# A change to a kernel

A Trainium2 kernel in raw Bass. Each change is traced through the code before it is run; then its result is given, and at the end why.

## The inputs

From the reference program:

~~~python
kernel_name = 'mk_seq_postln_d1_jaxref_r8_f21b35'
~~~

The reference program's inputs, by name, type and shape:

~~~text
L0_attn_x: float32 [8, 512, 128]
L0_attn_Wq: float32 [128, 128]
L0_attn_bq: float32 [128]
L0_attn_Wk: float32 [128, 128]
L0_attn_bk: float32 [128]
L0_attn_Wv: float32 [128, 128]
L0_attn_bv: float32 [128]
L0_attn_Wo: float32 [128, 128]
L0_attn_bo: float32 [128]
L0_ffn_wf: float32 [128, 128]
L0_ffn_uf: float32 [128, 128]
L0_ffn_bf: float32 [128]
L0_ffn_wi: float32 [128, 128]
L0_ffn_ui: float32 [128, 128]
L0_ffn_bi: float32 [128]
L0_ffn_wc: float32 [128, 128]
L0_ffn_uc: float32 [128, 128]
L0_ffn_bc: float32 [128]
L0_ffn_wo: float32 [128, 128]
L0_ffn_uo: float32 [128, 128]
L0_ffn_bo: float32 [128]
L0_ffn_in_c: float32 [128]
~~~

## The kernel

This version passes the check below. Parts that the changes do not touch are left out, as marked.

~~~python
from contextlib import ExitStack
import concourse.bass as bass
from concourse import mybir
ALU = mybir.AluOpType
ACT = mybir.ActivationFunctionType
F32 = mybir.dt.float32
F32R = mybir.dt.float32r
T = 8
N = 512
D = 128
C = N // D
DZ = D + 1
H = C // 2
STEPS = [(0, 0, C), (1, 0, C), (2, 0, C), (3, 0, C), (4, 0, H), (5, 0, H), (4, H, C), (6, 0, H),
         (7, 0, H), (5, H, C), (6, H, C), (7, H, C)]
FULL_PERIODS = 6
UNITS = [(0, 2, 0), (2, 2, 0), (4, 2, 0), (6, 2, 0), (0, 2, H), (2, 2, H), (4, 2, H), (6, 1, H), (7, 1, H)]
DVE_NORM = [1, 1, 2, 2, 2, 3, 0, 2, 2]
IN_PSUM = (6, 7, 8)
SHARED_LN = (0, 6)
BIAS_BY_PE = 4
DIRECT = (0, 4)
PRELOADED = (5, 6, 7, 8)
LN_EPS = 1e-5
Z_EPS = 1e-6
WK_T, WQ_T = range(2)
WV, WO_T = range(2)
GATES = 3
BQ, BF, BI, BC, C0, BV = range(6)
COLS = 6
BK_ROW, BOUT_ROW = range(2)
HIGH, LOW, ONE = 0, 32, 64
WARM_UP = 8
def build(nc, x, xt, w_kq, w_vo_in, w_gate, w_out, rows, att_row, out):
    with ExitStack() as ctx:
        def sb(name, shape, dt=F32):
            return ctx.enter_context(nc.sbuf_tensor(name, shape, dt))
        def bank(name):
            return ctx.enter_context(nc.psum_tensor(name, [D, N], F32))
        def sem(name):
            return ctx.enter_context(nc.semaphore(name))
# ... lines 42 to 53 left out
        minus_half = sb("minus_half", [D, C])
        minus_one = sb("minus_one", [D, 1])
        half_b = sb("half_b", [D, 2])
        s0 = sb("s0", [D, 1])
        first_b = sb("first_b", [D, GATES])
        wgate_hi = sb("wgate_hi", [D, 2 * GATES, D], F32R)
        wgate_lo = sb("wgate_lo", [D, 2 * GATES, D], F32R)
        uo_half = sb("uo_half", [D, D])
        bv_wide = sb("bv_wide", [D, D])
        w_vo = sb("w_vo", [D, D])
        bias_z = sb("bias_z", [D, DZ])
        eps_z = sb("eps_z", [D, DZ])
        row_hi = sb("row_hi", [LOW + 1, 2, D], F32R)
        row_parts = sb("row_parts", [D, 2, D], F32R)
        table = sb("table", [D, 1])
        ident_r = sb("ident_r", [D, D], F32R)
        g_hi = sb("g_hi", [D, H * D], F32R)
        g_lo = sb("g_lo", [D, H * D], F32R)
        k_exp = sb("k_exp", [D, 2, C, D])
        k_rows = sb("k_rows", [D, 2, C, D])
        q_exp = sb("q_exp", [D, 2, N])
        q_relu = sb("q_relu", [D, 2, N])
        q_cols = sb("q_cols", [D, 2, C, D])
        k_pair = sb("k_pair", [D, 2, D])
        k_sum = sb("k_sum", [D, 2, D])
        xk = sb("xk", [D, 2, D])
        kvo = sb("kvo", [D, 2, DZ])
        z_inv = sb("z_inv", [D, 2, C])
        x1 = sb("x1", [D, T, C, D])
        stats = sb("stats", [D, 2 * T, C, 3])
        minus_mean = sb("minus_mean", [D, T, C])
        var_eps = sb("var_eps", [D, 2 * T, C])
        rstd = sb("rstd", [D, 2 * T, C])
        shift = sb("shift", [D, T, C])
        x1_cols = sb("x1_cols", [D, T, C, D])
        x1_hi = sb("x1_hi", [D, T, N], F32R)
        x1_lo = sb("x1_lo", [D, T, N], F32R)
        th_f = sb("th_f", [D, N])
        th_i = sb("th_i", [D, N])
        th_c = sb("th_c", [D, N])
        keep = sb("keep", [D, N])
        new = sb("new", [D, N])
        s = sb("s", [D, 2, C, D])
        s_hi = sb("s_hi", [D, 2, N], F32R)
        s_lo = sb("s_lo", [D, 2, N], F32R)
        ps_k, ps_q = bank("ps_k"), bank("ps_q")
        ps_f, ps_i, ps_c = bank("ps_f"), bank("ps_i"), bank("ps_c")
        ps_x1 = bank("ps_x1")
        ps_ctx = ctx.enter_context(nc.psum_tensor("ps_ctx", [D, 2, N], F32))
        ctx_view = ps_ctx[:, :, 0:2 * DZ].rearrange("p b (c d) -> p b c d", d=DZ)
        g_bank = [ps_i[:, 0:H * D], ps_i[:, 0:H * D]]
        unit_bank = [ps_q[:], ps_f[:], ps_c[:], ps_x1[:], ps_q[:], ps_f[:], ps_c[:], ps_ctx[:, 0, H * D:],
                     ps_ctx[:, 1, H * D:]]
        gate_bank = [[ps_f, ps_i, ps_c], [ps_ctx[:, 0], ps_ctx[:, 1], ps_k]]
        kq_in, vo_in, gate_in, out_in = sem("kq_in"), sem("vo_in"), sem("gate_in"), sem("out_in")
        row_in, batt_in, bk_in = sem("row_in"), sem("batt_in"), sem("bk_in")
        x_rows_in = [sem(f"x_rows_in{t}") for t in range(T)]
        x_cols_in = [sem(f"x_cols_in{t}") for t in range(T)]
        ident_ok, ones_ok, minus_one_ok, pool_c = sem("ident_ok"), sem("ones_ok"), sem("minus_one_ok"), sem("pool_c")
        vecs_ok, rows_ok, eps_z_ok, dve_c = sem("vecs_ok"), sem("rows_ok"), sem("eps_z_ok"), sem("dve_c")
        s0_ok, halved_ok, uo_ok = sem("s0_ok"), sem("halved_ok"), sem("uo_ok")
        split_hi, split_lo, split_s_lo = sem("split_hi"), sem("split_lo"), sem("split_s_lo")
        setup_mm, bias_z_ok, w_vo_ok, first_b_ok = sem("setup_mm"), sem("bias_z_ok"), sem("w_vo_ok"), sem("first_b_ok")
        k_mm, k_exp_ok, k_ok = sem("k_mm"), sem("k_exp_ok"), sem("k_ok")
        bk_ok, k_bias_ok = sem("bk_ok"), sem("k_bias_ok")
        q_mm, q_exp_ok, q_relu_ok, q_ok = sem("q_mm"), sem("q_exp_ok"), sem("q_relu_ok"), sem("q_ok")
        k_pair_ok, k_sum_ok, xk_mm, xk_ok = sem("k_pair_ok"), sem("k_sum_ok"), sem("xk_mm"), sem("xk_ok")
        kvo_mm, kvo_ok = sem("kvo_mm"), sem("kvo_ok")
        ctx_mm, z_ok, y_ok = sem("ctx_mm"), sem("z_ok"), sem("y_ok")
        y_small_ok = sem("y_small_ok")
        st_ok, var_ok, var2_ok, rstd_ok, x1_ok = sem("st_ok"), sem("var_ok"), sem("var2_ok"), sem("rstd_ok"), sem("x1_ok")
        minus_mean_ok, shift_ok = sem("minus_mean_ok"), sem("shift_ok")
        minus_mean1_ok, shift1_ok, x1_act_ok = sem("minus_mean1_ok"), sem("shift1_ok"), sem("x1_act_ok")
        x1t_mm, x1c_ok, x1hi_ok, x1lo_ok = sem("x1t_mm"), sem("x1c_ok"), sem("x1hi_ok"), sem("x1lo_ok")
        f_mm, i_mm, c_mm = sem("f_mm"), sem("i_mm"), sem("c_mm")
        f_ok, i_ok, c_ok = sem("f_ok"), sem("i_ok"), sem("c_ok")
        keep_ok, new_ok, s_ok = sem("keep_ok"), sem("new_ok"), sem("s_ok")
        shi_ok = [sem(f"shi_ok{k}") for k in range(len(STEPS))]
        slo_ok = [sem(f"slo_ok{k}") for k in range(len(STEPS))]
        psum_w_mm = sem("psum_w_mm")
        out_mm, h_ok, w_ok, y2_ok, stored = sem("out_mm"), sem("h_ok"), sem("w_ok"), sem("y2_ok"), sem("stored")
        y2_act_ok = sem("y2_act_ok")
        g_pre_ok = sem("g_pre_ok")
        ident_r_ok, g_mm, g_hi_ok, g_lo_ok = sem("ident_r_ok"), sem("g_mm"), sem("g_hi_ok"), sem("g_lo_ok")
        block = ctx.enter_context(nc.Block())
        def small(a):
            return ps_k[:, 0:DZ] if a == T - 1 else ps_ctx[:, 1, 2 * DZ:3 * DZ]
        def ctx_of(b, half):
            if b < T - 1:
                return ctx_view[:, half]
            tile = ps_q[:, 0:2 * DZ] if half else ps_k[:, DZ:3 * DZ]
            return tile.rearrange("p (c d) -> p c d", d=DZ)
        def second_half(k):
            return STEPS[k][1] == H
        def before_in_bank(k):
            return max((j for j in range(k) if second_half(j) == second_half(k)), default=None)
        def dve_chunks(b):
            return range(H) if b in SHARED_LN else range(C)
        def x1_done(b, c):
            return sum(len(dve_chunks(j)) for j in range(b)) + c + 1
        def x1_low_done(t, c1):
            return t + 2 if t == T - 1 and c1 == C else t + 1
        def mean_of(n, c):
            return stats[:, n, c, 1:2]
        def rows_of(dram, t):
            return dram[t].rearrange("(p c) d -> p c d", c=C)
        def columns(k):
            _, c0, c1 = STEPS[k]
            return slice(c0 * D, c1 * D)
        def step_before(k):
            t, c0, _ = STEPS[k]
            return max(j for j in range(k) if STEPS[j][0] == t - 1 and STEPS[j][1] <= c0 < STEPS[j][2])
        def state(t):
            return s[:, t % 2].rearrange("p c d -> p (c d)")
        def blocks(u):
            t0, nt, c0 = UNITS[u]
            return [(t, c) for t in range(t0, t0 + nt) for c in (c0, c0 + 1)]
        def part_of(tile, u, t_first=0):
            t0, nt, c0 = UNITS[u]
            return tile[:, t_first + t0:t_first + t0 + nt, c0:c0 + H]
        def periods():
            for n in range(FULL_PERIODS):
                yield n + 1, n, n - 1 if n >= 1 else None, n - 2 if n >= 2 else None
        def sum_of(u):
            nt = UNITS[u][1]
            if u in IN_PSUM:
                return unit_bank[u][:, 0:nt * H * D].rearrange("p (t c d) -> p t c d", c=H, d=D)
            return part_of(x1, u)
        def act_norms(units):
            return sum(len(blocks(u)) - DVE_NORM[u] for u in range(units))
        @block.sync
        def _(sp):
            sp.dma_start(x_cols[:, 0], xt[0]).then_inc(x_cols_in[0], 16)
            sp.dma_start(row[:], rows.partition_broadcast(LOW + 1)).then_inc(row_in, 16)
            sp.dma_start(x_rows[:, 0], rows_of(x, 0)).then_inc(x_rows_in[0], 16)
            for t in range(1, T):
                sp.dma_start(x_cols[:, t], xt[t]).then_inc(x_cols_in[t], 16)
                sp.dma_start(x_rows[:, t], rows_of(x, t)).then_inc(x_rows_in[t], 16)
                if t == 1:
                    sp.dma_start(wgate[:], w_gate).then_inc(gate_in, 16)
                    sp.dma_start(bk_wide[:], rows[BK_ROW].partition_broadcast(D)).then_inc(bk_in, 16)
                if t == 3:
                    sp.dma_start(wout[:], w_out).then_inc(out_in, 16)
            for u, (t0, nt, c0) in enumerate(UNITS):
                sp.wait_ge(y2_ok, sum(DVE_NORM[:u + 1]))
                sp.wait_ge(y2_act_ok, act_norms(u + 1))
                sp.dma_start(out[t0:t0 + nt].rearrange("t (p c) d -> p t c d", c=C)[:, :, c0:c0 + H],
                             part_of(x1, u)).then_inc(stored, 16)
            sp.wait_ge(stored, 16 * len(UNITS))
        @block.gpsimd
        def _(pool):
            nc.gpsimd.memset(minus_one[:], -1.0).then_inc(minus_one_ok, 1)
            nc.gpsimd.memset(ident[:], 0.0).then_inc(pool_c, 1)
            nc.gpsimd.memset(minus_half[:], -0.5).then_inc(pool_c, 1)
            pool.wait_ge(pool_c, 2)
            nc.gpsimd.affine_select(out=ident[:], in_=ident[:], compare_op=ALU.not_equal, fill=1.0, base=0,
                                    pattern=[[-1, D]], channel_multiplier=1).then_inc(ident_ok, 1)
            def key_sums(a):
                pool.wait_ge(k_ok, a + 1)
                if a >= 1:
                    pool.wait_ge(k_sum_ok, a)
                nc.gpsimd.tensor_tensor(k_pair[:], k_rows[:, a % 2, 0:C // 2], k_rows[:, a % 2, C // 2:C],
                                        ALU.add).then_inc(k_pair_ok, 1)
                pool.wait_ge(k_pair_ok, a + 1)
                if a >= 2:
                    pool.wait_ge(kvo_mm, a - 1)
                nc.gpsimd.tensor_tensor(k_sum[:, a % 2], k_pair[:, 0], k_pair[:, 1], ALU.add).then_inc(k_sum_ok, 1)
            def reciprocal_root(b):
                pool.wait_ge(var_ok, b + 1)
                nc.gpsimd.tensor_tensor(rstd[:, b], var_eps[:, b], minus_half[:], ALU.pow).then_inc(rstd_ok, 1)
            def first_shift(b):
                pool.wait_ge(minus_mean1_ok, SHARED_LN.index(b) + 1)
                pool.wait_ge(rstd_ok, b + 1)
                nc.gpsimd.tensor_tensor(shift[:, b, H:C], minus_mean[:, b, H:C], rstd[:, b, H:C],
                                        ALU.mult).then_inc(shift1_ok, 1)
            def key_bias():
                pool.wait_ge(bk_in, 16)
                nc.gpsimd.tensor_scalar(bk_wide[:], bk_wide[:], 1.0, None, ALU.add).then_inc(bk_ok, 1)
            def second_variance(u):
                t0, nt, c0 = UNITS[u]
                pool.wait_ge(st_ok, T + u + 1)
                nc.gpsimd.tensor_scalar(part_of(var_eps, u, T), stats[:, T + t0:T + t0 + nt, c0:c0 + H, 2], 1.0 / D,
                                        LN_EPS, ALU.mult, ALU.add).then_inc(var2_ok, 1)
            def second_root(u):
                pool.wait_ge(var2_ok, u + 1)
                nt = UNITS[u][1]
                nc.gpsimd.tensor_tensor(part_of(rstd, u, T), part_of(var_eps, u, T),
                                        minus_half[:, 0:nt * H].rearrange("p (t c) -> p t c", c=H),
                                        ALU.pow).then_inc(rstd_ok, 1)
            def second_shift(u):
                t0, nt, c0 = UNITS[u]
                nc.gpsimd.tensor_scalar(part_of(minus_mean, u), stats[:, T + t0:T + t0 + nt, c0:c0 + H, 1], -1.0, None,
                                        ALU.mult).then_inc(minus_mean_ok, 1)
                pool.wait_ge(minus_mean_ok, u + 1)
                pool.wait_ge(rstd_ok, T + u + 1)
                nc.gpsimd.tensor_tensor(part_of(shift, u), part_of(minus_mean, u), part_of(rstd, u, T),
                                        ALU.mult).then_inc(shift_ok, 1)
            def state_low(k):
                pool.wait_ge(shi_ok[k], 1)
                t, part = STEPS[k][0], columns(k)
                nc.gpsimd.tensor_tensor(s_lo[:, t % 2, part], state(t)[:, part], s_hi[:, t % 2, part].bitcast(F32),
                                        ALU.subtract).then_inc(slo_ok[k], 1)
            def halve_weights():
                pool.wait_ge(gate_in, 16)
                nc.gpsimd.tensor_scalar(wgate[:, GATES:], wgate[:, GATES:], 0.5, None, ALU.mult).then_inc(halved_ok, 1)
            def halve_out_weight():
                pool.wait_ge(out_in, 16)
                nc.gpsimd.tensor_scalar(uo_half[:], wout[:, 1], 0.5, None, ALU.mult).then_inc(uo_ok, 1)
            key_sums(0)
            for k, a, b, t in periods():
                if t is not None and t >= 1:
                    state_low(t - 1)
                if b is not None:
                    reciprocal_root(b)
                    if b in SHARED_LN:
                        first_shift(b)
                key_sums(k)
                if a == 0:
                    halve_weights()
                    key_bias()
                if a == 2:
                    halve_out_weight()
            state_low(3)
            reciprocal_root(5)
            key_sums(7)
            state_low(4)
            reciprocal_root(6)
            first_shift(6)
            reciprocal_root(7)
            state_low(6)
            for u in range(len(UNITS)):
                second_variance(u)
                second_root(u)
                if DVE_NORM[u] < len(blocks(u)):
                    second_shift(u)
        @block.tensor
        def _(pe):
            def warm_up():
                pe.wait_ge(ones_ok, 1)
                for _ in range(WARM_UP):
                    nc.tensor.matmul(ps_f[:], ones_r[:], ones_r[:].unsqueeze(1).to_broadcast([D, C, D]),
                                     start=True, stop=True)
            def keys(a):
                if a == 0:
                    pe.wait_ge(kq_in, 16)
                pe.wait_ge(x_cols_in[a], 16)
                if a >= 1:
                    pe.wait_ge(k_exp_ok, a)
                    pe.wait_ge(k_ok, a)
                if a >= BIAS_BY_PE:
                    pe.wait_ge(k_bias_ok, a - BIAS_BY_PE + 1)
                for c in range(C):
                    mm = nc.tensor.matmul(ps_k[:, c * D:(c + 1) * D], x_cols[:, a, c], wkq[:, WK_T * D:(WK_T + 1) * D],
                                          start=(c == 0 and a < BIAS_BY_PE), stop=(a >= BIAS_BY_PE),
                                          skip_group_check=True)
                if a >= BIAS_BY_PE:
                    mm.then_inc(k_mm, 1)
                    return
                if a == 0:
                    pe.wait_ge(rows_ok, 1)
                nc.tensor.matmul(ps_k[:], ones_r[:], row_parts[:, BK_ROW].unsqueeze(1).to_broadcast([D, C, D]),
                                 start=False, stop=True, skip_group_check=True).then_inc(k_mm, 1)
            def queries(a):
                if a >= 1:
                    pe.wait_ge(q_relu_ok, a)
                nc.tensor.matmul(ps_q[:], wkq[:, WQ_T * D:(WQ_T + 1) * D], x_cols[:, a].rearrange("p c d -> p (c d)"),
                                 start=True, stop=True).then_inc(q_mm, 1)
            def keys_x(a):
                pe.wait_ge(x_rows_in[a], 16)
                pe.wait_ge(k_ok, a + 1)
                if 1 <= a < T - 1:
                    pe.wait_ge(y_small_ok, a)
                for c in range(C):
                    mm = nc.tensor.matmul(small(a)[:, 0:D], x_rows[:, a, c], k_rows[:, a % 2, c],
                                          start=(c == 0), stop=(c == C - 1))
                mm.then_inc(xk_mm, 1)
            def key_values(a):
                if a == 0:
                    pe.wait_ge(bias_z_ok, 1)
                    pe.wait_ge(w_vo_ok, 1)
                pe.wait_ge(k_sum_ok, a + 1)
                pe.wait_ge(xk_ok, a + 1)
                nc.tensor.matmul(small(a), k_sum[:, a % 2], bias_z[:], start=True, stop=False, skip_group_check=True)
                nc.tensor.matmul(small(a)[:, 0:D], xk[:, a % 2], w_vo[:], start=False, stop=True,
                                 skip_group_check=True).then_inc(kvo_mm, 1)
            def context(b):
                pe.wait_ge(q_ok, b + 1)
                pe.wait_ge(kvo_ok, b + 1)
                if 1 <= b < T - 1:
                    pe.wait_ge(y_ok, b)
                for c in range(C):
                    mm = nc.tensor.matmul(ctx_of(b, c // 2)[:, c % 2], q_cols[:, b % 2, c], kvo[:, b % 2],
                                          start=True, stop=True, skip_group_check=True)
                mm.then_inc(ctx_mm, 1)
            def x1_turned(b):
                if b == 0:
                    pe.wait_ge(ident_ok, 1)
                if b >= 1:
                    pe.wait_ge(x1c_ok, b)
                for c in range(C):
                    if c in dve_chunks(b):
                        pe.wait_ge(x1_ok, x1_done(b, c))
                    else:
                        pe.wait_ge(x1_act_ok, SHARED_LN.index(b) * H + c - H + 1)
                    mm = nc.tensor.transpose(ps_x1[:, c * D:(c + 1) * D], x1[:, b, c], ident[:])
                mm.then_inc(x1t_mm, 1)
            gates = [(f_ok, f_mm), (i_ok, i_mm), (c_ok, c_mm)]
            def gate_x_high(g, k):
                ps, used = gate_bank[second_half(k)][g], gates[g][0]
                t, part = STEPS[k][0], columns(k)
                if k == 0:
                    pe.wait_ge(split_lo, 1)
                elif before_in_bank(k) is not None:
                    pe.wait_ge(used, before_in_bank(k) + 1)
                elif g == 0:
                    pe.wait_ge(y_ok, T - 1)
                elif g == 1:
                    pe.wait_ge(y_small_ok, T - 1)
                else:
                    pe.wait_ge(y_ok, T)
                pe.wait_ge(x1hi_ok, t + 1)
# ... lines 375 to 378 left out
            def gate_x_low(g, k):
                ps, done = gate_bank[second_half(k)][g], gates[g][1]
                t, part = STEPS[k][0], columns(k)
                pe.wait_ge(x1lo_ok, x1_low_done(t, STEPS[k][2]))
                mm = nc.tensor.matmul(ps[:, part], wgate_hi[:, g], x1_lo[:, t, part], start=False, stop=(t == 0),
                                      skip_group_check=True)
                if t == 0:
                    mm.then_inc(done, 1)
            def gates_x(k):
                for g in range(GATES):
                    gate_x_high(g, k)
                for g in range(GATES):
                    gate_x_low(g, k)
# ... lines 392 to 404 left out
            def gates_x_high(k):
                for g in range(GATES):
                    gate_x_high(g, k)
            def gates_x_low(k):
                for g in range(GATES):
                    gate_x_low(g, k)
            def gates_s(k):
                for g in range(GATES):
                    gate_s(g, k)
            def out_x(u):
                ps = unit_bank[u]
                first_done = STEPS.index((T - 1, 0, H)) + 1
                if u == 0:
                    pe.wait_ge(out_in, 16)
# ... lines 419 to 423 left out
                if u == 4:
                    pe.wait_ge(w_ok, 1)
                pe.wait_ge(x1c_ok, T if u >= 3 else UNITS[u][0] + UNITS[u][1])
                if u in PRELOADED:
                    pe.wait_ge(g_pre_ok, PRELOADED.index(u) + 1)
                for j, (t, c) in enumerate(blocks(u)):
                    mm = nc.tensor.matmul(ps[:, j * D:(j + 1) * D], x1_cols[:, t, c], wout[:, 0],
                                          start=(j == 0 and u not in PRELOADED), stop=(u in PRELOADED),
                                          skip_group_check=True)
                if u in PRELOADED:
                    mm.then_inc(out_mm, 1)
                    return
                if u == 0 or u not in DIRECT:
                    return
                out_bias(u)
            def out_bias(u):
                ps, n = unit_bank[u], len(blocks(u))
                nc.tensor.matmul(ps[:, 0:n * D], ones_r[:], row_parts[:, BOUT_ROW].unsqueeze(1).to_broadcast([D, n, D]),
                                 start=False, stop=False, skip_group_check=True)
            def out_s(u):
                ps = unit_bank[u]
                if u == 0:
                    pe.wait_ge(uo_ok, 1)
                pe.wait_ge(s_ok, len(STEPS) if UNITS[u][2] else STEPS.index((T - 1, 0, H)) + 1)
                n = len(blocks(u))
                for j, (_, c) in enumerate(blocks(u)):
                    mm = nc.tensor.matmul(ps[:, j * D:(j + 1) * D], s[:, (T - 1) % 2, c], uo_half[:],
                                          start=False, stop=(j == n - 1), skip_group_check=True)
                mm.then_inc(out_mm, 1)
            def out_g(h):
                ps = g_bank[h]
                if h == 0:
                    pe.wait_ge(i_ok, STEPS.index((T - 1, 0, H)) + 1)
                else:
                    pe.wait_ge(g_lo_ok, 1)
                pe.wait_ge(uo_ok, 1)
                pe.wait_ge(s_ok, len(STEPS) if h else STEPS.index((T - 1, 0, H)) + 1)
                for j in range(H):
                    nc.tensor.matmul(ps[:, j * D:(j + 1) * D], s[:, (T - 1) % 2, h * H + j], uo_half[:],
# ... lines 463 to 465 left out
            def add_g(u):
                ps, nt = unit_bank[u], UNITS[u][1]
                if u == 1:
                    pe.wait_ge(ident_r_ok, 1)
                pe.wait_ge(g_hi_ok, 1)
                nc.tensor.matmul(ps[:, 0:nt * H * D], ident_r[:], g_hi[:].unsqueeze(1).to_broadcast([D, nt, H * D]),
                                 start=False, stop=False, skip_group_check=True)
                pe.wait_ge(g_lo_ok, 1)
                nc.tensor.matmul(ps[:, 0:nt * H * D], ident_r[:], g_lo[:].unsqueeze(1).to_broadcast([D, nt, H * D]),
                                 start=False, stop=True, skip_group_check=True).then_inc(out_mm, 1)
            def add_x1(u):
                t0, nt, c0 = UNITS[u]
                ps = unit_bank[u]
                pe.wait_ge(h_ok, u + 1)
                for j in range(nt):
                    mm = nc.tensor.matmul(ps[:, j * H * D:(j + 1) * H * D], ident[:],
                                          x1[:, t0 + j, c0:c0 + H].rearrange("p c d -> p (c d)"),
                                          start=False, stop=True, skip_group_check=True)
                mm.then_inc(psum_w_mm, 1)
            def setup_attention():
                pe.wait_ge(vo_in, 16)
                nc.tensor.matmul(ps_i[:, 0:D], wvo_in[:, WV], wvo_in[:, WO_T], start=True, stop=True,
                                 skip_group_check=True).then_inc(setup_mm, 1)
                pe.wait_ge(vecs_ok, 1)
                nc.tensor.matmul(ps_x1[:, 0:D], bv_wide[:], wvo_in[:, WO_T], start=True, stop=True,
                                 skip_group_check=True).then_inc(setup_mm, 1)
            def setup_gates():
                pe.wait_ge(halved_ok, 1)
                pe.wait_ge(s0_ok, 1)
                for g in range(GATES):
                    mm = nc.tensor.matmul(ps_c[:, g:g + 1], wgate[:, GATES + g], s0[:],
                                          start=True, stop=True, skip_group_check=True)
                mm.then_inc(setup_mm, 1)
# ... lines 499 to 502 left out
            for k, a, b, t in periods():
# ... lines 504 to 516 left out
                if t == 0:
# ... lines 518 to 526 left out
                    continue
                if t is not None:
                    gates_x(t)
                    keys_x(a)
                    gate_s(0, t)
                key_values(a)
                if a == 1:
                    setup_gates()
                if t is not None:
                    gate_s(1, t)
                    gate_s(2, t)
# ... lines 538 to 591 left out
        def _(act):
# ... lines 593 to 597 left out
            def key_exp(a):
                act.wait_ge(k_mm, a + 1)
                nc.scalar.activation(k_exp[:, a % 2].rearrange("p c d -> p (c d)"), ps_k[:], ACT.Exp,
                                     bias=minus_one[:, 0:1]).then_inc(k_exp_ok, 1)
            def query_exp(a):
                act.wait_ge(q_mm, a + 1)
                nc.scalar.activation(q_exp[:, a % 2], ps_q[:], ACT.Exp, bias=col[:, BQ:BQ + 1]).then_inc(q_exp_ok, 1)
                nc.scalar.activation(q_relu[:, a % 2], ps_q[:], ACT.Relu, bias=col[:, BQ:BQ + 1]).then_inc(q_relu_ok, 1)
            def tanh(g, done, k, made, out_tile, scale, bias, ok):
                ps, part = gate_bank[second_half(k)][g], columns(k)
                act.wait_ge(done, k + 1)
                if k >= 1:
                    act.wait_ge(made, step_before(k) + 1)
                nc.scalar.activation(out_tile[:, part], ps[:, part], ACT.Tanh, bias=bias, scale=scale).then_inc(ok, 1)
            def forget_tanh(k):
                tanh(0, f_mm, k, keep_ok, th_f, 0.5, half_b[:, 0:1] if k else first_b[:, 0:1], f_ok)
            def input_tanh(k):
                tanh(1, i_mm, k, new_ok, th_i, 0.5, half_b[:, 1:2] if k else first_b[:, 1:2], i_ok)
                tanh(2, c_mm, k, new_ok, th_c, 1.0, col[:, BC:BC + 1] if k else first_b[:, 2:3], c_ok)
            def gates_tanh(k):
                forget_tanh(k)
                input_tanh(k)
            def state_high(k):
                act.wait_ge(s_ok, k + 1)
                t, part = STEPS[k][0], columns(k)
                nc.scalar.activation(s_hi[:, t % 2, part], state(t)[:, part], ACT.Copy).then_inc(shi_ok[k], 1)
            def g_high():
                act.wait_ge(g_mm, 1)
                nc.scalar.activation(g_hi[:], g_bank[0], ACT.Copy).then_inc(g_hi_ok, 1)
            def preload(u):
                nt = UNITS[u][1]
                act.wait_ge(g_mm, 2)
                if u == 5:
                    act.wait_ge(w_ok, 2)
                if u == 6:
                    act.wait_ge(w_ok, 3)
                nc.scalar.activation(unit_bank[u][:, 0:nt * H * D].rearrange("p (t m) -> p t m", t=nt),
                                     g_bank[1].unsqueeze(1).to_broadcast([D, nt, H * D]),
                                     ACT.Copy).then_inc(g_pre_ok, 1)
            def out_tanh(u):
                ps, n = unit_bank[u], len(blocks(u)) * D
                act.wait_ge(out_mm, u + 1)
                nc.scalar.activation(ps[:, 0:n], ps[:, 0:n], ACT.Tanh).then_inc(h_ok, 1)
            def normalise(u):
                act.wait_ge(shift_ok, u + 1)
                for t, c in blocks(u)[DVE_NORM[u]:]:
                    nc.scalar.activation(x1[:, t, c], sum_of(u)[:, t - UNITS[u][0], c - UNITS[u][2]], ACT.Identity,
                                         bias=shift[:, t, c:c + 1], scale=rstd[:, T + t, c:c + 1]).then_inc(y2_act_ok, 1)
            def first_normalise(b):
                act.wait_ge(shift1_ok, SHARED_LN.index(b) + 1)
                for c in range(H, C):
                    nc.scalar.activation(x1[:, b, c], x1[:, b, c], ACT.Identity, bias=shift[:, b, c:c + 1],
                                         scale=rstd[:, b, c:c + 1]).then_inc(x1_act_ok, 1)
            def key_bias(a):
                if a == BIAS_BY_PE:
                    act.wait_ge(bk_ok, 1)
                act.wait_ge(k_ok, a)
                nc.scalar.activation(ps_k[:].rearrange("p (c d) -> p c d", d=D),
                                     bk_wide[:].unsqueeze(1).to_broadcast([D, C, D]), ACT.Copy).then_inc(k_bias_ok, 1)
            def xk_copy(a):
                act.wait_ge(xk_mm, a + 1)
                nc.scalar.activation(xk[:, a % 2], small(a)[:, 0:D], ACT.Copy).then_inc(xk_ok, 1)
            def x1_high(b):
                act.wait_ge(x1t_mm, b + 1)
                nc.scalar.activation(x1_hi[:, b], ps_x1[:], ACT.Copy).then_inc(x1hi_ok, 1)
            def x1_whole(b):
                act.wait_ge(x1lo_ok, x1_low_done(b, C))
                nc.scalar.activation(x1_cols[:, b].rearrange("p c d -> p (c d)"), ps_x1[:],
                                     ACT.Copy).then_inc(x1c_ok, 1)
# ... lines 667 to 673 left out
            for k, a, b, t in periods():
# ... lines 675 to 677 left out
                if a == 1:
                    xk_copy(a)
                    act.wait_ge(halved_ok, 1)
                    nc.scalar.activation(wgate_hi[:, GATES:2 * GATES], wgate[:, GATES:2 * GATES],
                                         ACT.Copy).then_inc(split_hi, 1)
                if t is not None and t >= 1:
                    state_high(t - 1)
                if t is not None:
                    x1_whole(t)
                if a == 2:
# ... lines 688 to 694 left out
                if a > 2:
                    xk_copy(a)
                if t is not None:
                    forget_tanh(t)
                    key_bias(k + 1)
                    input_tanh(t)
                if b is not None:
                    x1_high(b)
            key_exp(7)
# ... lines 704 to 752 left out
        def _(dve):
            def setup():
# ... lines 755 to 768 left out
                dve.wait_ge(ones_ok, 1)
                nc.vector.tensor_scalar(bv_wide[:], ones_r[:].bitcast(F32), col[:, BV:BV + 1], None,
                                        ALU.mult).then_inc(vecs_ok, 1)
                nc.vector.tensor_scalar(half_b[:], col[:, BF:BI + 1], 0.5, None, ALU.mult).then_inc(dve_c, 1)
                nc.vector.tensor_scalar(s0[:], col[:, C0:C0 + 1], 2.0, None, ALU.mult).then_inc(s0_ok, 1)
            def setup_products():
                dve.wait_ge(batt_in, 16)
                nc.vector.tensor_scalar(eps_z[:, 0:D], batt[:], Z_EPS, None, ALU.mult).then_inc(eps_z_ok, 1)
                dve.wait_ge(setup_mm, 2)
                nc.vector.tensor_tensor(bias_z[:, 0:D], ps_x1[:, 0:D], batt[:], ALU.add).then_inc(bias_z_ok, 1)
            def first_biases():
                dve.wait_ge(setup_mm, 3)
                nc.vector.tensor_tensor(first_b[:], ps_c[:, 0:GATES], col[:, BF:BC + 1], ALU.add).then_inc(first_b_ok, 1)
                dve.wait_ge(first_b_ok, 1)
                nc.vector.tensor_scalar(first_b[:, 0:2], first_b[:, 0:2], 0.5, None, ALU.mult).then_inc(first_b_ok, 1)
            def split_low():
                dve.wait_ge(split_hi, 1)
                nc.vector.tensor_tensor(wgate_lo[:, 0:GATES], wgate[:, 0:GATES], wgate_hi[:, 0:GATES].bitcast(F32),
                                        ALU.subtract).then_inc(split_lo, 1)
            def split_state_low():
                dve.wait_ge(split_hi, 2)
                nc.vector.tensor_tensor(wgate_lo[:, GATES:], wgate[:, GATES:], wgate_hi[:, GATES:].bitcast(F32),
                                        ALU.subtract).then_inc(split_s_lo, 1)
            def statistics(b):
                for c in range(0, C, 2):
                    st = nc.vector.bn_stats(stats[:, b, c:c + 2].rearrange("p c m -> p (c m)"),
                                            x1[:, b, c:c + 2].rearrange("p c d -> p d c"))
                st.then_inc(st_ok, 1)
            def variance(b):
                dve.wait_ge(st_ok, b + 1)
                nc.vector.tensor_scalar(var_eps[:, b], stats[:, b, :, 2], 1.0 / D, LN_EPS, ALU.mult,
                                        ALU.add).then_inc(var_ok, 1)
                if b in SHARED_LN:
                    nc.vector.tensor_scalar(minus_mean[:, b, H:C], stats[:, b, H:C, 1], -1.0, None,
                                            ALU.mult).then_inc(minus_mean1_ok, 1)
            def normalise(b):
                dve.wait_ge(rstd_ok, b + 1)
                for c in dve_chunks(b):
                    nc.vector.tensor_scalar(x1[:, b, c], x1[:, b, c], mean_of(b, c), rstd[:, b, c:c + 1],
                                            ALU.subtract, ALU.mult).then_inc(x1_ok, 1)
            def reciprocal_z(b):
                dve.wait_ge(ctx_mm, b + 1)
                if b < T - 1:
                    nc.vector.reciprocal(z_inv[:, b % 2].rearrange("p (b c) -> p b c", c=2),
                                         ctx_view[:, :, :, D]).then_inc(z_ok, 1)
                    return
                for half in range(2):
                    nc.vector.reciprocal(z_inv[:, b % 2, half * H:half * H + H], ctx_of(b, half)[:, :, D]).then_inc(z_ok, 1)
            def residual(b, chunks, done):
                dve.wait_ge(z_ok, b + 1 if b < T - 1 else T + 1)
                for c in chunks:
                    ins = nc.vector.scalar_tensor_tensor(x1[:, b, c], ctx_of(b, c // 2)[:, c % 2, 0:D],
                                                         z_inv[:, b % 2, c:c + 1], x_rows[:, b, c, 0:D], ALU.mult, ALU.add)
                ins.then_inc(done, 1)
            def x1_low(b, c0=0, c1=C):
                dve.wait_ge(x1hi_ok, b + 1)
                part = slice(c0 * D, c1 * D)
                nc.vector.tensor_tensor(x1_lo[:, b, part], ps_x1[:, part], x1_hi[:, b, part].bitcast(F32),
                                        ALU.subtract).then_inc(x1lo_ok, 1)
            def key_max(a):
                dve.wait_ge(k_exp_ok, a + 1)
                nc.vector.scalar_tensor_tensor(k_rows[:, a % 2], k_exp[:, a % 2], 1.0,
                                               ps_k[:].rearrange("p (c d) -> p c d", d=D), ALU.min,
                                               ALU.max).then_inc(k_ok, 1)
            def kept_state(k):
                t, part = STEPS[k][0], columns(k)
                dve.wait_ge(f_ok, k + 1)
                if t == 0:
                    nc.vector.tensor_scalar(keep[:], th_f[:], 1.0, s0[:, 0:1], ALU.add, ALU.mult).then_inc(keep_ok, 1)
                else:
                    nc.vector.scalar_tensor_tensor(keep[:, part], th_f[:, part], 1.0, state(t - 1)[:, part],
                                                   ALU.add, ALU.mult).then_inc(keep_ok, 1)
            def new_state(k):
                part = columns(k)
                dve.wait_ge(i_ok, k + 1)
                dve.wait_ge(c_ok, k + 1)
                nc.vector.scalar_tensor_tensor(new[:, part], th_i[:, part], 1.0, th_c[:, part],
                                               ALU.add, ALU.mult).then_inc(new_ok, 1)
            def next_state(k):
                t, part = STEPS[k][0], columns(k)
                dve.wait_ge(keep_ok, k + 1)
                dve.wait_ge(new_ok, k + 1)
                nc.vector.scalar_tensor_tensor(state(t)[:, part], keep[:, part], 0.5, new[:, part],
                                               ALU.mult, ALU.add).then_inc(s_ok, 1)
            def step(k):
                kept_state(k)
                new_state(k)
                next_state(k)
            def state_low(k):
                dve.wait_ge(shi_ok[k], 1)
                t, part = STEPS[k][0], columns(k)
                nc.vector.tensor_tensor(s_lo[:, t % 2, part], state(t)[:, part], s_hi[:, t % 2, part].bitcast(F32),
                                        ALU.subtract).then_inc(slo_ok[k], 1)
            def attention_end(b):
                residual(b, range(H, C), y_small_ok)
                residual(b, range(H), y_ok)
                dve.wait_ge(y_ok, b + 1)
                dve.wait_ge(y_small_ok, b + 1)
                statistics(b)
                variance(b)
            def query_sum(a):
                dve.wait_ge(q_exp_ok, a + 1)
                dve.wait_ge(q_relu_ok, a + 1)
                nc.vector.scalar_tensor_tensor(q_cols[:, a % 2].rearrange("p c d -> p (c d)"), q_exp[:, a % 2], 1.0,
                                               q_relu[:, a % 2], ALU.min, ALU.add).then_inc(q_ok, 1)
            def key_values(a):
                if a == 0:
                    dve.wait_ge(eps_z_ok, 1)
                dve.wait_ge(kvo_mm, a + 1)
                nc.vector.tensor_tensor(kvo[:, a % 2], small(a), eps_z[:], ALU.add).then_inc(kvo_ok, 1)
            setup()
            key_max(0)
            setup_products()
            query_sum(0)
            for k, a, b, t in periods():
# ... lines 884 to 889 left out
                if b == 1:
# ... lines 891 to 896 left out
                    variance(b)
                else:
                    attention_end(b)
                if a == 1:
# ... lines 901 to 904 left out
                key_max(k)
                if a > 1:
                    query_sum(k)
                if a > 2:
                    key_values(a)
                normalise(b)
                if a == 1:
                    split_low()
                    first_biases()
                    query_sum(k)
                if t is not None:
                    kept_state(t)
                    new_state(t)
                    reciprocal_z(a)
                    next_state(t)
                if b >= 1:
                    x1_low(b)
            attention_end(5)
            key_max(7)
            query_sum(7)
            key_values(6)
            normalise(5)
            kept_state(4)
            new_state(4)
            reciprocal_z(6)
            key_values(7)
            next_state(4)
            residual(6, range(H, C), y_small_ok)
            x1_low(5)
            residual(6, range(H), y_ok)
            dve.wait_ge(y_ok, 7)
            dve.wait_ge(y_small_ok, 7)
            statistics(6)
            variance(6)
            reciprocal_z(7)
            residual(7, range(H), y_ok)
            residual(7, range(H, C), y_small_ok)
            normalise(6)
            dve.wait_ge(y_ok, 8)
            dve.wait_ge(y_small_ok, 8)
            statistics(7)
            variance(7)
            step(5)
            x1_low(6)
            state_low(5)
            normalise(7)
            step(6)
            step(7)
            x1_low(7, 0, H)
            state_low(7)
            x1_low(7, H, C)
            def g_low():
                dve.wait_ge(g_hi_ok, 1)
                nc.vector.tensor_tensor(g_lo[:], g_bank[0], g_hi[:].bitcast(F32), ALU.subtract).then_inc(g_lo_ok, 1)
            def second_residual(u):
                t0, nt, c0 = UNITS[u]
                dve.wait_ge(h_ok, u + 1)
                nc.vector.tensor_tensor(part_of(x1, u), part_of(x1, u),
                                        unit_bank[u][:, 0:nt * H * D].rearrange("p (t c d) -> p t c d", c=H, d=D),
                                        ALU.add).then_inc(w_ok, 1)
            def second_statistics(u):
                t0, nt, c0 = UNITS[u]
                if u in IN_PSUM:
                    dve.wait_ge(psum_w_mm, IN_PSUM.index(u) + 1)
                else:
                    dve.wait_ge(w_ok, u + 1)
                for t in range(t0, t0 + nt):
                    st = nc.vector.bn_stats(stats[:, T + t, c0:c0 + H].rearrange("p c m -> p (c m)"),
                                            sum_of(u)[:, t - t0].rearrange("p c d -> p d c"))
                st.then_inc(st_ok, 1)
            def second_normalise(u):
                dve.wait_ge(rstd_ok, T + u + 1)
                for t, c in blocks(u)[:DVE_NORM[u]]:
                    nc.vector.tensor_scalar(x1[:, t, c], sum_of(u)[:, t - UNITS[u][0], c - UNITS[u][2]], mean_of(T + t, c),
                                            rstd[:, T + t, c:c + 1], ALU.subtract, ALU.mult).then_inc(y2_ok, 1)
            step(8)
            step(9)
            second_residual(0)
            state_low(9)
            g_low()
            second_statistics(0)
            step(10)
            second_residual(1)
            state_low(10)
            second_statistics(1)
            second_residual(2)
            second_normalise(0)
            step(11)
            second_statistics(2)
            second_normalise(1)
            second_residual(3)
            second_statistics(3)
            second_normalise(2)
            second_residual(4)
            second_statistics(4)
            second_normalise(3)
            for u in range(5, len(UNITS)):
                if u not in IN_PSUM:
                    second_residual(u)
                second_statistics(u)
                second_normalise(u - 1)
            second_normalise(len(UNITS) - 1)
def kernel(**inputs):
    import numpy as np
    import concourse.bacc as bacc
    from concourse.bass_utils import run_bass_kernel_spmd
    i = {name.removeprefix("L0_"): np.asarray(a) for name, a in inputs.items()}
    x = np.ascontiguousarray(i["attn_x"])
    xt = np.ascontiguousarray(x.reshape(T, D, C, D).transpose(0, 3, 2, 1))
    def packed(*mats):
        return np.ascontiguousarray(np.stack(mats, axis=1))
    cols = packed(i["attn_bq"], i["ffn_bf"], i["ffn_bi"], i["ffn_bc"], i["ffn_in_c"], i["attn_bv"])
    arrays = {
        "x": x,
        "xt": xt,
        "w_kq": np.ascontiguousarray(np.concatenate([i["attn_Wk"].T, i["attn_Wq"].T, cols], axis=1)),
        "w_vo_in": packed(i["attn_Wv"], i["attn_Wo"].T),
        "w_gate": packed(*(i["ffn_" + n].T for n in ("wf", "wi", "wc", "uf", "ui", "uc"))),
        "w_out": packed(i["ffn_wo"].T, i["ffn_uo"].T),
        "rows": np.ascontiguousarray(np.stack([i["attn_bk"], i["ffn_bo"]])),
        "att_row": i["attn_bo"],
    }
    nc = bacc.Bacc("TRN2", target_bir_lowering=False, num_devices=1)
    aps = [nc.dram_tensor(n, a.shape, F32, kind="ExternalInput").ap() for n, a in arrays.items()]
    out = nc.dram_tensor("out", (T, N, D), F32, kind="ExternalOutput").ap()
    build(nc, *aps, out)
    return run_bass_kernel_spmd(nc, [arrays], core_ids=[0]).results[0]["out"]
~~~

## The check

Each version is built for the chip and then run in the instruction-level simulator with its race detector on. The run must end, and the outputs must be finite and agree with the reference within bounds. A version can fail by a data race, a semaphore race, a deadlock, NaN or inf, wrong values, a read of memory that it has not written, or a refusal by the build. The simulator fills memory that was never written with NaN and refuses most reads of bytes that still belong to an earlier tile.

## Change 1, to the kernel above

~~~diff
--- before.py
+++ after.py
@@ -121,7 +121,7 @@
         kvo_mm, kvo_ok = sem("kvo_mm"), sem("kvo_ok")
         ctx_mm, z_ok, y_ok = sem("ctx_mm"), sem("z_ok"), sem("y_ok")
         y_small_ok = sem("y_small_ok")
-        st_ok, var_ok, var2_ok, rstd_ok, x1_ok = sem("st_ok"), sem("var_ok"), sem("var2_ok"), sem("rstd_ok"), sem("x1_ok")
+        st_ok, var_ok, var2_ok, minus_mean2_ok, rstd_ok, x1_ok = sem("st_ok"), sem("var_ok"), sem("var2_ok"), sem("minus_mean2_ok"), sem("rstd_ok"), sem("x1_ok")
         minus_mean_ok, shift_ok = sem("minus_mean_ok"), sem("shift_ok")
         minus_mean1_ok, shift1_ok, x1_act_ok = sem("minus_mean1_ok"), sem("shift1_ok"), sem("x1_act_ok")
         x1t_mm, x1c_ok, x1hi_ok, x1lo_ok = sem("x1t_mm"), sem("x1c_ok"), sem("x1hi_ok"), sem("x1lo_ok")
@@ -235,16 +235,22 @@
                 nc.gpsimd.tensor_scalar(part_of(var_eps, u, T), stats[:, T + t0:T + t0 + nt, c0:c0 + H, 2], 1.0 / D,
                                         LN_EPS, ALU.mult, ALU.add).then_inc(var2_ok, 1)
             def second_root(u):
-                pool.wait_ge(var2_ok, u + 1)
+                if u in IN_PSUM:
+                    pool.wait_ge(var_ok, T + IN_PSUM.index(u) + 1)
+                else:
+                    pool.wait_ge(var2_ok, u + 1)
                 nt = UNITS[u][1]
                 nc.gpsimd.tensor_tensor(part_of(rstd, u, T), part_of(var_eps, u, T),
                                         minus_half[:, 0:nt * H].rearrange("p (t c) -> p t c", c=H),
                                         ALU.pow).then_inc(rstd_ok, 1)
             def second_shift(u):
                 t0, nt, c0 = UNITS[u]
-                nc.gpsimd.tensor_scalar(part_of(minus_mean, u), stats[:, T + t0:T + t0 + nt, c0:c0 + H, 1], -1.0, None,
-                                        ALU.mult).then_inc(minus_mean_ok, 1)
-                pool.wait_ge(minus_mean_ok, u + 1)
+                if u not in IN_PSUM:
+                    nc.gpsimd.tensor_scalar(part_of(minus_mean, u), stats[:, T + t0:T + t0 + nt, c0:c0 + H, 1], -1.0,
+                                            None, ALU.mult).then_inc(minus_mean2_ok, 1)
+                    pool.wait_ge(minus_mean2_ok, u + 1)
+                else:
+                    pool.wait_ge(minus_mean_ok, IN_PSUM.index(u) + 1)
                 pool.wait_ge(rstd_ok, T + u + 1)
                 nc.gpsimd.tensor_tensor(part_of(shift, u), part_of(minus_mean, u), part_of(rstd, u, T),
                                         ALU.mult).then_inc(shift_ok, 1)
@@ -282,7 +288,8 @@
             reciprocal_root(7)
             state_low(6)
             for u in range(len(UNITS)):
-                second_variance(u)
+                if u not in IN_PSUM:
+                    second_variance(u)
                 second_root(u)
                 if DVE_NORM[u] < len(blocks(u)):
                     second_shift(u)
@@ -972,6 +979,15 @@
                     st = nc.vector.bn_stats(stats[:, T + t, c0:c0 + H].rearrange("p c m -> p (c m)"),
                                             sum_of(u)[:, t - t0].rearrange("p c d -> p d c"))
                 st.then_inc(st_ok, 1)
+            def second_variance(u):
+                t0, nt, c0 = UNITS[u]
+                dve.wait_ge(st_ok, T + u + 1)
+                made = stats[:, T + t0:T + t0 + nt, c0:c0 + H]
+                nc.vector.tensor_scalar(part_of(var_eps, u, T), made[:, :, :, 2], 1.0 / D, LN_EPS, ALU.mult,
+                                        ALU.add).then_inc(var_ok, 1)
+                if DVE_NORM[u] < len(blocks(u)):
+                    nc.vector.tensor_scalar(part_of(minus_mean, u), made[:, :, :, 1], -1.0, None,
+                                            ALU.mult).then_inc(minus_mean_ok, 1)
             def second_normalise(u):
                 dve.wait_ge(rstd_ok, T + u + 1)
                 for t, c in blocks(u)[:DVE_NORM[u]]:
@@ -1002,6 +1018,8 @@
                 if u not in IN_PSUM:
                     second_residual(u)
                 second_statistics(u)
+                if u in IN_PSUM:
+                    second_variance(u)
                 second_normalise(u - 1)
             second_normalise(len(UNITS) - 1)
 def kernel(**inputs):
~~~

### Trace

1. Hunks in order.
 - Semaphore line: six names, six `sem(...)` calls; `minus_mean2_ok` is new, placed fourth on both sides.
 - Pool `second_root`: for u in `IN_PSUM` = (6, 7, 8) the wait becomes `var_ok >= T + IN_PSUM.index(u) + 1`; otherwise `var2_ok` stays.
 - Pool `second_shift`: for u < 6 the negated mean signals `minus_mean2_ok`; for IN_PSUM units Pool writes no mean and waits on `minus_mean_ok`.
 - Pool tail loop: `second_variance` is skipped for 6, 7, 8.
 - New DVE `second_variance`: writes `var_eps` (signals `var_ok`) and, conditionally, `minus_mean` (signals `minus_mean_ok`).
 - DVE tail loop: calls it after `second_statistics(u)` for u in IN_PSUM.

2. Unpacking and semaphore supply. Left: st_ok, var_ok, var2_ok, minus_mean2_ok, rstd_ok, x1_ok. Right: the same order. Adding up the printed declarations gives about 120 semaphores with the new one, against the 256 on the core, of which some are reserved. Supply is no obstacle.

3. Which units take the shift? `len(blocks(u))` is nt * 2: 4 for u = 0..6 and 2 for u = 7, 8. `DVE_NORM` is 1,1,2,2,2,3,0,2,2. The condition `DVE_NORM[u] < len(blocks(u))` holds for u = 0..6 and fails for 7 and 8 (2 < 2).

4. `minus_mean2_ok`. The increments come from Pool at u = 0..5, and the waits are u + 1 = 1..6. First trip: one increment, wait 1. Middle, u = 3: four increments, wait 4. Last, u = 5: six, wait 6. No unit below 6 is skipped, so the count never lags. One engine makes all increments, each followed by its own wait.

5. `minus_mean_ok`. Could two engines now increment it and blur the wait? The Pool increment has moved to `minus_mean2_ok`, so only DVE increments it, once, at u = 6. Pool waits for `IN_PSUM.index(6) + 1` = 1 and also uses it only there. Units 7 and 8 neither increment nor wait. The counts agree exactly.

6. `var_ok`. The first-layer-norm calls `variance(0)` to `variance(7)` give 8 increments: b = 0..4 in the periods (the b = 1 branch calls `variance(b)` explicitly, the others use `attention_end`), then 5 in `attention_end(5)`, and 6 and 7 explicitly. FULL_PERIODS = 6 gives b = 0..4 from a-1, and `attention_end(5)` follows. Total T = 8. The new calls give 9, 10, 11 for u = 6, 7, 8. Pool waits for 9, 10, 11. Could an early 9 satisfy `reciprocal_root(7)`, which waits for 8? All increments are DVE's, whose queue is strict FIFO according to the Trainium skill's PSUM page, and the ninth also follows many waits that depend on Pool's `rstd_ok`. Each threshold has one meaning.

7. `st_ok` on DVE. Totals: 8 from `statistics`, then one per unit. Unit 6 makes the fifteenth increment; the new DVE wait is `T + u + 1` = 15. Unit 7 waits 16, unit 8 waits 17. The instruction making that increment is issued by `second_statistics(u)` immediately before, so no deadlock. The wait is needed: the Trainium skill's VectorE page says the DRAIN does not make a same-engine read-after-write safe, and this wait stands in front of both new reads of `stats`. For unit 6 there are two `bn_stats` and only the last increments; FIFO on one engine places the first one before it.

8. Operands. `made = stats[:, T+t0:T+t0+nt, c0:c0+H]` is [128, nt, 2, 3]; `made[:, :, :, 2]` is [128, nt, 2]. `part_of(var_eps, u, T)` selects rows T+t0.. of the 2T axis: [128, nt, 2]. `part_of(minus_mean, u)` selects [128, 2, 2] for unit 6 in a [D, T, C] tile. Everything is F32 in SBUF, with immediates, so nothing about PSUM port or write width arises. Field 2 times 1/D plus LN_EPS, and field 1 times -1, are the same arithmetic Pool did.

9. Does new DVE writing race with anything in those bytes? Unit 6 is (4, 2, H): `minus_mean[:, 4:6, 2:4]`. Earlier writers: `variance` writes b = 0 and 6, columns H:C; Pool's units 0 to 5 write t 0..7 at c 0:2 and t 0..3 at c 2:4. None meets t 4, 5 at 2:4. `var_eps` rows: unit 6 has 12, 13; unit 7 has 14; unit 8 has 15, all at columns 2:4. Pool's unit 3 writes rows 14, 15 at columns 0:2, and units 4 and 5 write rows 8..11. The sets are disjoint.

10. What does Pool read, and is it ordered? `second_root(6)` reads `var_eps` behind `var_ok >= 9`. `second_shift(6)` reads `minus_mean` behind `minus_mean_ok >= 1`, then `rstd` behind `rstd_ok >= 15`, its own seventh tail root. The removed Pool `st_ok` wait guarded the stats reads, which left with it; DVE's 15 precedes `var_ok` 9, so the order survives indirectly as well.

11. Consumers in ACT. `normalise(6)` waits `shift_ok >= 7`; the Pool shifts u = 0..6 still give 7. It reads ps_c for unit 6, after the DVE `bn_stats` of that bank: st_ok 15, then var_ok 9, then rstd, then shift. The bank separation stands. It also overwrites x1 that `add_x1(6)` read; `psum_w_mm >= 1` precedes the `bn_stats`, so that chain stands too.

12. Cycle search. DVE trip u = 6: statistics(6), variance(6), then `second_normalise(5)` waits `rstd_ok >= 14`. Pool's unit 5 needs only st_ok 14 and its own signals, already available. Trip 7: variance(7), then wait 15; Pool's root(6) needs var_ok 9, signalled a trip earlier. Trip 8: wait 16 needs var_ok 10, signalled earlier. The final wait 17 needs var_ok 11, issued in trip 8. Nothing runs backwards.

13. The parts left out (gate_s, out_x, setup and others) are untouched by the diff; whether they use these semaphores cannot be read.

14. Weighing: no fault found. The riskiest new access is Pool's read of DVE-written `minus_mean[:, 4:6, 2:4]`, closed by `pool.wait_ge(minus_mean_ok, IN_PSUM.index(u) + 1)` with a single DVE increment. The forecast is that the version passes.

Verdict before the run: it passes the check (chance of passing: 96 in 100).

### Result

The version passed the check.

## Why change 1 passed

A near version failed with a semaphore race:

~~~text
SemaphoreRace: DVE (I-1751) increments semaphore 162:var2_ok from 6 to 7 and is not ordered after Pool (I-237)'s wait for it >= 6, which can be met by Pool (I-235) (incremented it to 6) and also by this update: on hardware the wait may pass after either.
~~~

From that version to this one:

~~~diff
--- before.py
+++ after.py
@@ -122,5 +122,5 @@
         ctx_mm, z_ok, y_ok = sem("ctx_mm"), sem("z_ok"), sem("y_ok")
         y_small_ok = sem("y_small_ok")
-        st_ok, var_ok, var2_ok, rstd_ok, x1_ok = sem("st_ok"), sem("var_ok"), sem("var2_ok"), sem("rstd_ok"), sem("x1_ok")
+        st_ok, var_ok, var2_ok, minus_mean2_ok, rstd_ok, x1_ok = sem("st_ok"), sem("var_ok"), sem("var2_ok"), sem("minus_mean2_ok"), sem("rstd_ok"), sem("x1_ok")
         minus_mean_ok, shift_ok = sem("minus_mean_ok"), sem("shift_ok")
         minus_mean1_ok, shift1_ok, x1_act_ok = sem("minus_mean1_ok"), sem("shift1_ok"), sem("x1_act_ok")
@@ -236,5 +236,8 @@
                                         LN_EPS, ALU.mult, ALU.add).then_inc(var2_ok, 1)
             def second_root(u):
-                pool.wait_ge(var2_ok, u + 1)
+                if u in IN_PSUM:
+                    pool.wait_ge(var_ok, T + IN_PSUM.index(u) + 1)
+                else:
+                    pool.wait_ge(var2_ok, u + 1)
                 nt = UNITS[u][1]
                 nc.gpsimd.tensor_tensor(part_of(rstd, u, T), part_of(var_eps, u, T),
@@ -245,6 +248,8 @@
                 if u not in IN_PSUM:
                     nc.gpsimd.tensor_scalar(part_of(minus_mean, u), stats[:, T + t0:T + t0 + nt, c0:c0 + H, 1], -1.0,
-                                            None, ALU.mult).then_inc(minus_mean_ok, 1)
-                pool.wait_ge(minus_mean_ok, u + 1)
+                                            None, ALU.mult).then_inc(minus_mean2_ok, 1)
+                    pool.wait_ge(minus_mean2_ok, u + 1)
+                else:
+                    pool.wait_ge(minus_mean_ok, IN_PSUM.index(u) + 1)
                 pool.wait_ge(rstd_ok, T + u + 1)
                 nc.gpsimd.tensor_tensor(part_of(shift, u), part_of(minus_mean, u), part_of(rstd, u, T),
@@ -980,5 +985,5 @@
                 made = stats[:, T + t0:T + t0 + nt, c0:c0 + H]
                 nc.vector.tensor_scalar(part_of(var_eps, u, T), made[:, :, :, 2], 1.0 / D, LN_EPS, ALU.mult,
-                                        ALU.add).then_inc(var2_ok, 1)
+                                        ALU.add).then_inc(var_ok, 1)
                 if DVE_NORM[u] < len(blocks(u)):
                     nc.vector.tensor_scalar(part_of(minus_mean, u), made[:, :, :, 1], -1.0, None,
~~~

The easiest break was a counter incremented by two engines. In the near version Pool raised `var2_ok` for units 0 to 5 and DVE's `second_variance(6)` raised it again. The message names Pool I-237's wait for >= 6, which is `second_root(5)`, Pool I-235, its `second_variance(5)`, and DVE I-1751. DVE issues that update before `second_normalise(5)`, its first wait for `rstd_ok` 14. Its previous wait, in `second_normalise(4)`, asks only for 13, so nothing puts the update after Pool's wait or after the sixth increment that the wait counted, and either increment could supply the sixth count.

Here DVE's `ALU.add).then_inc(var_ok, 1)` adds to a counter that only DVE raises in the printed code, and Pool waits with `pool.wait_ge(var_ok, T + IN_PSUM.index(u) + 1)`, which is 9, 10, 11. Even the ninth increment comes after `normalise(7)` has waited for `rstd_ok` 8, hence after Pool's wait for `var_ok` 8. The negated mean is split the same way: Pool's six go to `minus_mean2_ok` and DVE's one to `minus_mean_ok`. The near version's shared `minus_mean_ok` had the same form; the message does not name it.

The deciding rule, which the message shows broken: no update that is ordered neither after a wait nor after the increments that the wait counts may also be able to meet it.

On a chip. No chip run of this version is shown, and a pass in the simulator leaves that open.

The trace in hindsight. The forecast was right. Step 6 decided it, with step 5 for the mean: each asked whether another increment could meet a wait and closed it on a single incrementing engine; step 6 adds the `rstd_ok` chain. Step 4 does the same for `minus_mean2_ok`. Recounted: 120 semaphores with the new one, `var_ok` 9 to 11, `st_ok` 15 to 17, `rstd_ok` 14 to 17, seven shifts. Step 13 leaves the omitted lines open; the pass settles that for the simulator only.

To carry over. When part of a Pool job moves to DVE, check each semaphore it signals: if both engines would increment it, look for a wait that the new increment could also meet with nothing ordering it after that wait or after the increments that the wait counts.
